# A change to a kernel

A Trainium2 kernel in raw Bass. Each change is traced through the code before it is run; then its result is given, and at the end why.

## The inputs

From the reference program:

~~~python
kernel_name = 'mk_cond_seq_d1_seqx_r2_49be34'
~~~

The reference program's inputs, by name, type and shape:

~~~text
x: float32 [2, 2048, 512]
cond_1024: float32 [2, 512]
L0_cond_norm_g: float32 [512]
L0_cond_norm_b: float32 [512]
L0_cond_Wq: float32 [512, 512]
L0_cond_bq: float32 [512]
L0_cond_Wk: float32 [512, 512]
L0_cond_bk: float32 [512]
L0_cond_Wv: float32 [512, 512]
L0_cond_bv: float32 [512]
L0_cond_emb_W: float32 [512, 1024]
L0_cond_emb_b: float32 [1024]
L0_cond_sn_g: float32 [512]
L0_cond_sn_b: float32 [512]
L0_cond_out_W: float32 [512, 512]
L0_cond_out_b: float32 [512]
~~~

## The kernel

This version passes the check below. Parts that the changes do not touch are left out, as marked.

~~~python
import math
from contextlib import ExitStack
import concourse.bass as bass
from concourse import mybir
F32 = mybir.dt.float32
F16 = mybir.dt.float16
I32 = mybir.dt.int32
ALU = mybir.AluOpType
ACT = mybir.ActivationFunctionType
AX = mybir.AxisListType
P = 128
HEADS = 16
# ... lines 13 to 21 left out
def linear_attention_block(nc, x, cond, norm_g, norm_b, Wq, bq, Wk, bk, Wv, bv, emb_W, emb_b,
                           sn_g, sn_b, out_W, out_b, out):
    B, T, D = x.shape
# ... lines 25 to 27 left out
    NP = T // (2 * P)
# ... lines 29 to 36 left out
    with ExitStack() as ctx:
# ... lines 38 to 72 left out
        k_all = sb("k_all", [P, NP, 2, D])
# ... lines 74 to 81 left out
        acc = sb("acc", [P, 2, D])
        m_col = sb("m_col", [P, C])
        m_diag = sb("m_diag", [P, C, P])
        m_row = m_diag[:, :, :].rearrange("p j c -> p (j c)")
        ek = sb("ek", [P, 2, 2, D])
        ekh, ekl = (x_in[:, n, :, :].rearrange("p u c -> p (u c)").bitcast(F16)
# ... lines 88 to 101 left out
        gT = ek[:, :, :, :].rearrange("p a u c -> p (a u) c")
        y_sb = ek
        spare = k_all[:, :, :, :].rearrange("p i u c -> p (i u c)")
        PAIR = 2 * D
        t_sb = spare[:, 0:PAIR].rearrange("p (u c) -> p u c", u=2)
        sT = spare[:, PAIR:2 * PAIR].bitcast(F16).rearrange("p (s u j c) -> p s u j c", s=2, u=2, j=C)
        fo = spare[:, 2 * PAIR:4 * PAIR].rearrange("p (a u c) -> p a u c", a=2, u=2)
        xr = spare[:, 4 * PAIR:8 * PAIR].rearrange("p (a u c) -> p a u c", a=4, u=2)
        wk_raw, wo_raw = (spare[:, n * C * D:(n + 1) * C * D].rearrange("p (j n) -> p j n", j=C) for n in range(2))
        wq_raw = wk_raw
        SNG, SNB, OUTB, COND, EMBB, EMB = 3, 4, 5, 6, 7, 9
        emb_a = ek[:, :, :, :].rearrange("p a u c -> p (a u) c").rearrange("p (j h) c -> p j (h c)", h=2)
        emb_b2 = q_sb[:, :, :, :].rearrange("p a u c -> p (a u) c").rearrange("p (j h) c -> p j (h c)", h=2)
        scratch = nc.dram_tensor("rows_scratch", [B, 4 * D], F32, kind="Internal").ap()
        ps = ctx.enter_context(nc.psum_tensor("ps", [P, 8, D], F32))
        ps16 = ps[:, :, :].bitcast(F16)
        Q_BANK, K_BANK, EQT_BANK, Y_BANK, OUT_BANK, ST_BANK = 0, 2, 2, 4, 6, 7
        G_BANK, M_BANK, CTX_BANK = 2, 6, 6
        names = """prm_in bias_in rows_in x_in_done wk_in wq_in wv_in wo_in emb_in const_ready prm_T cols_ready
            silu_ready silu2_ready emb_done emb_kept scr_out wide_in stat_ready statT stat_max_done
# ... lines 122 to 128 stand in the diff
        S = {n: sem(n) for n in names}
        block = ctx.enter_context(nc.Block())
        def starts(g, n):
            return isinstance(g, int) and g < n
        def ahead(i, g, u, n):
            return i + (u + n) // 2, g + (u + n) // 2, (u + n) % 2
        def lives(i):
            return not isinstance(i, int) or 0 <= i < NP
        def over_tiles(eng, b, peel, step):
            first = b * NP
            for u in range(-1, 2 * peel):
                step(u // 2, first + u // 2, u % 2)
            with eng.Fori(peel, NP - 3) as i:
                for u in range(2):
                    step(i, i + first, u)
        def over_pairs(eng, b, peel, end, step):
            first = b * NP
            peeled = peel if b == 0 else 0
            for i in range(peeled):
                step(i, first + i)
            with eng.Fori(peeled, end) as i:
                step(i, i + first)
        @block.sync
        def _(sp):
            sp.dma_start(x_in[:, 0, :, :], x_v[0]).then_inc(S["x_in_done"], 16)
            sp.dma_start(wk_raw, chunked(Wk)).then_inc(S["wk_in"], 16)
            for n in range(1, 4):
                sp.wait_ge(S["x_in_done"], 16 * n)
                sp.dma_start(x_in[:, n, :, :], x_v[n]).then_inc(S["x_in_done"], 16)
            sp.dma_start(emb_a, chunked(emb_W)[:, 0:2, :]).then_inc(S["emb_in"], 16)
            sp.dma_start(emb_b2, chunked(emb_W)[:, 2:4, :]).then_inc(S["emb_in"], 16)
            sp.dma_start(wv[:, :, :], chunked(Wv)).then_inc(S["wv_in"], 16)
            def load_x(g):
                sp.wait_ge(S["x_in_done"], 16 * g)
                if not starts(g, 4):
                    sp.wait_ge(S["z_ready"], 2 * g - 6)
                sp.dma_start(x_in[:, g % 4, :, :], x_v[g]).then_inc(S["x_in_done"], 16)
            def load_residual(g):
                if not starts(g, 1):
                    sp.wait_ge(S["xr_in"], 16 * g)
                sp.dma_start(xr[:, g % 4, :, :], x_v[g]).then_inc(S["xr_in"], 16)
            def store(g):
                if not starts(g, 1):
                    sp.wait_ge(S["stored"], 16 * g)
                sp.wait_ge(S["out_ready"], 2 * g + 2)
                sp.dma_start(out_v[g], fo[:, g % 2, :, :]).then_inc(S["stored"], 16)
            for b in range(B):
                first = b * NP
                for i in range(4 if b == 0 else 6, NP):
                    load_x(first + i)
                if b + 1 < B:
# ... lines 180 to 185 stand in the diff
                    sp.dma_start(wo_raw, chunked(out_W)).then_inc(S["wo_in"], 16)
                    sp.wait_ge(S["bound_diag"], 1)
                    sp.dma_start(scratch.rearrange("b (r n) -> b r n", n=D), wide[0:B, 3:7, :]).then_inc(S["scr_out"], 16)
                    sp.wait_ge(S["scr_out"], 16)
                    sp.dma_start(wide[:, 3:NB, :].rearrange("p n c -> p (n c)"),
                                 scratch.rearrange("b r -> (b r)").rearrange("(o r) -> o r", o=1)
                                 .broadcast_to([P, 4 * B * D])).then_inc(S["wide_in"], 16)
                sp.wait_ge(S["ksub_done"], first + NP)
                for i in range(4):
                    load_residual(first + i)
                def step(i, g):
                    store(g)
                    load_residual(g + 4)
                if b + 1 < B:
                    sp.wait_ge(S["g_pair"], first + NP)
                    load_x(first + NP + 2)
# ... lines 202 to 204 left out
                over_pairs(sp, b, 1, NP - 4, step)
                for i in range(NP - 4, NP):
                    store(first + i)
            sp.wait_ge(S["stored"], 16 * B * NP)
        @block.gpsimd
        def _(pool):
# ... lines 211 to 217 left out
            def low_z(g, i):
                pool.wait_ge(S["zh_ready"], g + 1)
                pool.tensor_tensor(zl[:, bass.ts(i, 2), :], z_sb[:, g % 2, :, :], zh[:, bass.ts(i, 2), :],
                                   ALU.subtract).then_inc(S["zl_ready"], 1)
            def modulation_rows():
# ... lines 223 to 229 left out
                link(1, wide[0:B, EMB:EMB + 2, :], wide[0:B, EMB:EMB + 2, :], wide[0:B, EMBB:EMBB + 2, :], ALU.add)
                link(2, row(EMB), row(EMB), ones[0:B, 0:1].broadcast_to([B, D]), ALU.add)
                link(3, row(SNG), row(SNG), row(EMB), ALU.mult)
                link(4, row(SNB), row(SNB), row(EMB), ALU.mult)
                link(5, row(SNB), row(SNB), row(EMB + 1), ALU.add)
                link(6, row(OUTB), row(OUTB), row(COND), ALU.mult)
            def sub_max(g, i):
                if not starts(g, 2):
                    pool.wait_ge(S["s_done"], g - 1)
                    pool.wait_ge(S["ekl_ready"], g - 1)
                pool.tensor_tensor(ek[:, g % 2, :, :], k_all[:, i, :, :],
                                   m_row.rearrange("p (o c) -> p o c", o=1).broadcast_to([P, 2, D]),
                                   ALU.subtract).then_inc(S["ksub_done"], 1)
            def split_low(w, raw, n):
                pool.wait_ge(S["w_high"], n)
                pool.tensor_tensor(w[:, 1, :, :], raw, w[:, 0, :, :], ALU.subtract).then_inc(S["w_ready"], 1)
            def sub_q_max(g, u):
# ... lines 247 to 249 left out
                pool.tensor_tensor(q, q, m.broadcast_to([P, HEADS, DH]), ALU.subtract).then_inc(S["qsub_done"], 1)
# ... lines 251 to 254 left out
            def residual(g, u, b):
                pool.wait_ge(S["xr_in"], 16 * g + 16)
                r = xr[:, g % 4, u, :]
                pool.tensor_tensor(r, r, batch_row(GOB, b), ALU.add).then_inc(S["xg_ready"], 1)
            def add_residual(g, u, b):
# ... lines 260 to 262 left out
                pool.wait_ge(S["wide_in"], 16)
                pool.wait_ge(S["gated"], 2 * g + u + 1)
                pool.wait_ge(S["xg_ready"], 2 * g + u + 1)
                pool.tensor_tensor(fo[:, g % 2, u, :], fo[:, g % 2, u, :], xr[:, g % 4, u, :],
                                   ALU.add).then_inc(S["out_ready"], 1)
            for b in range(B):
                first = b * NP
                if b == 0:
                    for n in range(3):
                        low_z(n, n)
                    pool.memset(acc[:, :, :], LOWEST).then_inc(S["acc_cleared"], 1)
                with pool.Fori(3, NP) as i:
                    low_z(i + first, i)
                pool.wait_ge(S["kT_done"], b + 1)
                pool.memset(acc[:, :, :], 0.0).then_inc(S["acc_cleared"], 1)
                pool.wait_ge(S["mrow_ready"], b + 1)
                if b > 0:
# ... lines 280 to 286 stand in the diff
                        sub_max(first + i, i)
                        if i == 3:
                            modulation_rows()
                        if i in (5, 7):
                            low_z(first + NP + i // 2 - 2, i // 2 - 2)
                        if i == 6:
                            split_low(wq, wq_raw, 1)
                if b == 0:
                    split_low(wo, wo_raw, 2)
                else:
                    with pool.Fori(2, NP) as i:
                        sub_max(i + first, i)
                for t in range(4):
                    sub_q_max(first + t // 2, t % 2)
                    if t == 0 and b + 1 < B:
                        pool.wait_ge(S["s_sum"], b + 1)
                        pool.memset(acc[:, :, :], LOWEST).then_inc(S["acc_cleared"], 1)
                if b == 0:
                    pool.wait_ge(S["wide_in"], 16)
                def step(i, g, u):
                    i1, g1, u1 = ahead(i, g, u, 1)
                    i4, g4, u4 = ahead(i, g, u, 4)
                    i0, g0, u0 = ahead(i, g, u, -2)
                    if lives(i4) and not (isinstance(i4, int) and i4 < 2):
                        sub_q_max(g4, u4)
                    if lives(i1):
                        modulate(g1, u1, b)
                    if lives(i):
                        residual(g, u, b)
                    if lives(i0):
                        add_residual(g0, u0, b)
# ... lines 318 to 326 stand in the diff
                act.dma_start(prm[n * C:(n + 1) * C, :], rows(v)).then_inc(S["prm_in"], 16)
            act.dma_start(prm[2 * C:NR, :], cond.rearrange("b (j p) -> (b j) p", p=P)).then_inc(S["prm_in"], 16)
            for n, v in enumerate((bk, bq, bv)):
                act.dma_start(wide[0:1, n, :], v.rearrange("(o c) -> o c", o=1)).then_inc(S["bias_in"], 16)
            for n, v in ((SNG, sn_g), (SNB, sn_b), (OUTB, out_b)):
                act.dma_start(wide[0:B, n, :], v.rearrange("(o c) -> o c", o=1).broadcast_to([B, D])
                              ).then_inc(S["rows_in"], 16)
            act.dma_start(wide[0:B, EMBB:EMBB + 2, :].rearrange("b n c -> b (n c)"),
                          emb_b.rearrange("(o c) -> o c", o=1).broadcast_to([B, 2 * D])).then_inc(S["rows_in"], 16)
            act.dma_start(wide[0:B, COND, :], cond).then_inc(S["rows_in"], 16)
            act.wait_ge(S["cols_ready"], 1)
            act.activation(silu_t[:, :], cols[:, 2 * C:NR], ACT.Tanh, scale=0.5).then_inc(S["silu_ready"], 1)
            def keep_out(g, u, b):
                act.wait_ge(S["o_done"], 2 * g + u + 1)
                if u == 0 and not starts(g, 2):
                    act.wait_ge(S["stored"], 16 * g - 16)
                act.activation(fo[:, g % 2, u, :], ps[:, OUT_BANK, :], ACT.Identity,
                               scale=inv_o[:, b:b + 1]).then_inc(S["fin_ready"], 1)
            def normalise_z(g):
                act.wait_ge(S["stat_ready_z"], g + 1)
                if not starts(g, 2):
                    act.wait_ge(S["zl_ready"], g - 1)
                for u in range(2):
                    act.activation(z_sb[:, g % 2, u, :], x_in[:, g % 4, u, :], ACT.Identity,
                                   bias=z_nmr[:, g % 2, u:u + 1],
                                   scale=root[:, g % 2, u:u + 1]).then_inc(S["z_ready"], 1)
            def high_z(g, i):
                act.wait_ge(S["z_ready"], 2 * g + 2)
                act.activation(zh[:, bass.ts(i, 2), :], z_sb[:, g % 2, :, :], ACT.Copy).then_inc(S["zh_ready"], 1)
            def keep_zT(g, i, u):
                if u == 0:
# ... lines 358 to 368 stand in the diff
            def exp_q(g, u):
                act.wait_ge(S["qsub_done"], 2 * g + u + 1)
                q = q_sb[:, g % 2, u, :]
                act.activation(q, q, ACT.Exp).then_inc(S["qexp_done"], 1)
            def keep_eqT(g, u):
                act.wait_ge(S["eqT_done"], 2 * g + u + 1)
                if not starts(g, 1):
                    act.wait_ge(S["y_done"], 2 * g + u - 1)
                act.activation(eqT[:, u, :, :].rearrange("p j c -> p (j c)"), ps[:, EQT_BANK + u, :],
                               ACT.Copy).then_inc(S["eqT_ready"], 1)
            def normalise_y(g, u):
                act.wait_ge(S["ystat_ready"], 2 * g + u + 1)
                y = y_sb[:, g % 2, u, :]
                act.activation(y, y, ACT.Identity, bias=y_nmr[:, g % 2, u:u + 1],
                               scale=y_root[:, g % 2, u:u + 1]).then_inc(S["n_ready"], 1)
            def tanh_h(g, u):
                act.wait_ge(S["cols_ready"], 1)
# ... lines 386 to 393 left out
            def keep_row(n, bank):
                act.wait_ge(S["bias_done"], n + 1)
                act.activation(wide[:, n, :], ps[:, bank, :], ACT.Copy).then_inc(S["bias_ready"], 1)
            def scale_split_high(w, raw, n):
# ... lines 398 to 406 left out
                act.activation(w[:, 0, :, :], raw, ACT.Copy).then_inc(S["w_high"], 1)
            normalise_z(0)
            high_z(0, 0)
# ... lines 410 to 416 left out
            for n in range(1, 3):
                normalise_z(n)
                high_z(n, n)
            for b in range(B):
                first = b * NP
                def step_a(i, g):
                    if not (b > 0 and isinstance(i, int)):
                        for u in range(2):
                            keep_zT(g + 1, i + 1, u)
                    normalise_z(g + 3)
                    high_z(g + 3, i + 3)
                step_a(0, first)
                with act.Fori(1, NP - 3) as i:
                    step_a(i, i + first)
                for i in range(NP - 2, NP):
                    for u in range(2):
                        keep_zT(first + i, i, u)
                if b == 0:
# ... lines 435 to 445 stand in the diff
                        if i == 3:
                            for j in range(C):
                                act.activation(wv[:, j, :], wv[:, j, :], ACT.Identity,
                                               scale=cols[:, j:j + 1]).then_inc(S["wv_ready"], 1)
                        if i == 5:
                            scale_split_high(wq, wq_raw, 1)
                        if i in (4, 6):
                            n = i // 2 - 2
                            normalise_z(first + NP + n)
                            act.wait_ge(S["g_pair"], first + n + 1)
# ... lines 456 to 462 stand in the diff
                    scale_split_high(wo, wo_raw, 2)
                act.wait_ge(S["g_pair"], first + NP)
                act.wait_ge(S["s_done"], first + NP)
                act.activation(gT[:, 0:2, :], ps[:, G_BANK:G_BANK + 2, :], ACT.Copy).then_inc(S["gT_ready"], 1)
                for t in range(3):
                    exp_q(first + t // 2, t % 2)
                def step(i, g, u):
                    i0, g0, u0 = ahead(i, g, u, -1)
                    i9, g9, u9 = ahead(i, g, u, -2)
# ... lines 472 to 482 stand in the diff
                    if lives(i4) and not (isinstance(i4, int) and i4 < 2):
                        exp_q(g4, u4)
                    if lives(i1):
                        tanh_h(g1, u1)
                step(-2, first - 2, 1)
                step(-1, first - 1, 0)
# ... lines 489 to 503 stand in the diff
                return dve.scalar_tensor_tensor(out=tmp, in0=y, scalar=y, in1=half, op0=ALU.mult, op1=ALU.mult)
            def newton_root(y, tmp):
                return dve.scalar_tensor_tensor(out=y, in0=tmp, scalar=-1.5, in1=y, op0=ALU.add, op1=ALU.mult)
            def first_guess(y, half):
                return dve.tensor_scalar(y.bitcast(I32), half.bitcast(I32), -0.5, float(GUESS), ALU.mult, ALU.add)
            def stats_x(g, u):
                dve.wait_ge(S["x_in_done"], 16 * g + 16)
                if not starts(g, 1):
                    dve.wait_ge(S["x_step"], X_STEPS * g - X_STEPS + 2)
                dve.bn_stats(bn6[:, u, :], x_in[:, g % 4, u, :]).then_inc(S["x_stats"], 1)
            def aggregate_x(g):
                if not starts(g, 1):
                    dve.wait_ge(S["stat_ready_z"], g)
                dve.wait_ge(S["x_stats"], 2 * g + 2)
                dve.memset(root_t[:, :], 0.0)
                for u in range(2):
                    dve.bn_aggr(mv[:, u, :], bn6[:, u, :]).then_inc(S["x_step"], 1)
            def halve_x(g):
                dve.wait_ge(S["x_step"], X_STEPS * g + 2)
                dve.tensor_scalar(half_v[:, :], mv[:, :, 1], EPS, 0.5 / Z_SCALE ** 2, ALU.add,
                                  ALU.mult).then_inc(S["x_step"], 1)
            def guess_x(g):
                if not starts(g, 2):
                    dve.wait_ge(S["z_ready"], 2 * g - 2)
                dve.wait_ge(S["x_step"], X_STEPS * g + 3)
                first_guess(root[:, g % 2, :], half_v[:, :]).then_inc(S["x_step"], 1)
            def square_x(g, n):
                dve.wait_ge(S["x_step"], X_STEPS * g + 4 * n + 4)
                for u in range(2):
                    newton_square(root[:, g % 2, u:u + 1], half_v[:, u:u + 1],
                                  root_t[:, u:u + 1]).then_inc(S["x_step"], 1)
            def root_x(g, n):
                dve.wait_ge(S["x_step"], X_STEPS * g + 4 * n + 6)
                for u in range(2):
                    newton_root(root[:, g % 2, u:u + 1], root_t[:, u:u + 1]).then_inc(S["x_step"], 1)
            def finish_x(g):
                dve.wait_ge(S["x_step"], X_STEPS * g + 16)
# ... lines 541 to 556 stand in the diff
                dve.scalar_tensor_tensor(out=k_all[:, i, u, :], in0=ps[:, bank, :], scalar=inv_k[:, 0:1],
                                         in1=kb_row, op0=ALU.mult, op1=ALU.add).then_inc(S["k_ready"], 1)
            def running_max(g, i, u):
                dve.wait_ge(S["k_ready"], 2 * g + u + 1)
                if not starts(g, 1):
                    dve.wait_ge(S["kmax_done"], 2 * g + u - 1)
                dve.tensor_tensor(acc[:, u, :], acc[:, u, :], k_all[:, i, u, :], ALU.max).then_inc(S["kmax_done"], 1)
            def split_ek(g):
                dve.wait_ge(S["ekh_ready"], g + 1)
                if not starts(g, 2):
                    dve.wait_ge(S["g_pair"], g - 1)
                dve.tensor_tensor(ekl[:, g % 2, :, :], ek[:, g % 2, :, :], ekh[:, g % 2, :, :],
                                  ALU.subtract).then_inc(S["ekl_ready"], 1)
                if not starts(g, 1):
                    dve.wait_ge(S["s_done"], g)
                dve.tensor_tensor(acc[:, :, :], acc[:, :, :], ek[:, g % 2, :, :], ALU.add).then_inc(S["s_done"], 1)
            def keep_q(g, u):
# ... lines 574 to 576 left out
                dve.scalar_tensor_tensor(out=q_sb[:, g % 2, u, :], in0=ps[:, Q_BANK + u, :], scalar=inv_q[:, 0:1],
                                         in1=qb_row, op0=ALU.mult, op1=ALU.add).then_inc(S["q_evac"], 1)
# ... lines 579 to 605 left out
            def halve_y(g, u):
                dve.wait_ge(S["y_step"], y_at(g, u) + 1)
                dve.tensor_scalar(y_half_v[:, u:u + 1], y_mv[:, u, 1:2], EPS, 0.5, ALU.add,
# ... lines 609 to 624 left out
            def shift_h(g, u, b):
                dve.wait_ge(S["mul_ready"], 2 * g + u + 1)
                y = y_sb[:, g % 2, u, :]
                dve.tensor_tensor(y, y, batch_row(ADD, b), ALU.add).then_inc(S["h_ready"], 1)
            def silu_h(g, u):
                dve.wait_ge(S["tanh_ready"], 2 * g + u + 1)
                y = y_sb[:, g % 2, u, :]
                dve.scalar_tensor_tensor(out=y, in0=t_sb[:, u, :], scalar=1.0, in1=y, op0=ALU.add,
                                         op1=ALU.mult).then_inc(S["s_ready"], 1)
            def low_s(g, u, b):
                dve.wait_ge(S["sh_ready"], 2 * g + u + 1)
                dve.scalar_tensor_tensor(out=sT[:, 1, u, :, :].rearrange("p j c -> p (j c)"), in0=ps[:, ST_BANK, :],
                                         scalar=top_r[:, 3 + b:4 + b],
                                         in1=sT[:, 0, u, :, :].rearrange("p j c -> p (j c)"), op0=ALU.mult,
                                         op1=ALU.subtract).then_inc(S["sl_ready"], 1)
# ... lines 640 to 644 left out
            front(0)
# ... lines 646 to 649 left out
            dve.scalar_tensor_tensor(out=silu2[:, :], in0=silu_t[:, :], scalar=1.0, in1=cols[:, 2 * C:NR],
                                     op0=ALU.add, op1=ALU.mult).then_inc(S["silu2_ready"], 1)
# ... lines 652 to 677 left out
            for j in range(C):
                dve.wait_ge(S["wk_hi"], j + 1)
                last = dve.scalar_tensor_tensor(out=wk[:, 1, j, :], in0=wk_raw[:, j, :],
                                                scalar=norm_top[:, 0, j:j + 1], in1=wk[:, 0, j, :], op0=ALU.mult,
                                                op1=ALU.subtract)
            last.then_inc(S["wk_ready"], 1)
            for n in range(1, 4):
                front(n)
# ... lines 686 to 691 left out
            def bound_silu():
# ... lines 693 to 695 left out
                link(dve.scalar_tensor_tensor(out=bound[:, 0:1], in0=bound[:, 0:1], scalar=math.sqrt(D) * 1.01,
                                              in1=bound[:, 1:2], op0=ALU.mult, op1=ALU.add))
# ... lines 698 to 707 left out
            for b in range(B):
# ... lines 709 to 735 left out
                    if comes:
                        stats_x(g + 5, 0)
                    if roots:
                        square_x(g + 4, 0)
                    if comes:
                        stats_x(g + 5, 1)
                    if roots:
                        root_x(g + 4, 0)
                        square_x(g + 4, 1)
                        root_x(g + 4, 1)
                dve.wait_ge(S["kT_done"], b + 1)
                dve.tensor_reduce(m_col[:, :], ps[:, M_BANK:M_BANK + 2, :].rearrange("p u (j t) -> p j u t", j=C),
                                  AX.XY, ALU.max).then_inc(S["ctx_step"], 1)
                dve.wait_ge(S["ctx_step"], 6 * b + 1)
                dve.tensor_tensor(m_diag[:, :, :], ident[:, :].rearrange("p (o c) -> p o c", o=1).broadcast_to([P, C, P]),
                                  m_col[:, :].rearrange("p (j o) -> p j o", o=1).broadcast_to([P, C, P]),
# ... lines 752 to 759 stand in the diff
                        split_ek(first + i)
                        if i in (3, 5):
                            front(first + NP + i // 2 - 1)
                        if i == 2:
                            size_weight(1, wq_raw, S["wq_in"], True)
                        elif i == 3:
                            size_all(1)
                        elif i == 4:
                            scale_weight(1, inv_q)
                            size_weight(2, wo_raw, S["wo_in"], False)
                        elif i == 5:
                            size_all(2)
                        elif i == 6:
                            scale_weight(2, None)
                            bound_silu()
                    scale_silu()
                else:
                    with dve.Fori(2, NP) as i:
                        split_ek(i + first)
                if b == 0:
                    dve.wait_ge(S["bias_ready"], 3)
                dve.wait_ge(S["g_pair"], first + NP)
                dve.wait_ge(S["s_done"], first + NP)
                dve.tensor_copy(gT[:, 2:4, :], ps[:, G_BANK + 2:G_BANK + 4, :]).then_inc(S["gT_ready"], 1)
# ... lines 784 to 787 left out
                dve.wait_ge(S["s_sum"], b + 1)
                dve.reciprocal(r_s[:, :], ps[:, CTX_BANK + 1, 0:C]).then_inc(S["ctx_step"], 1)
                dve.wait_ge(S["ctx_step"], 6 * b + 2)
                dve.wait_ge(S["ctx_done"], b + 1)
                for r in range(HC):
# ... lines 793 to 796 left out
                    last.then_inc(S["ctx_step"], 1)
                dve.wait_ge(S["ctx_step"], 6 * b + 6)
                for r in range(HC):
                    q = slice(r * DH, (r + 1) * DH)
                    last = dve.tensor_tensor(
                        ctx_bd[q, :, r, 0:DH], ctx_bd[q, :, r, 0:DH],
                        wide[q, 2, :].rearrange("p (j c) -> p j c", j=C)[:, :, q], ALU.add)
                    last.then_inc(S["ctx_ready"], 1)
                def step(i, g, u):
                    i1, g1, u1 = ahead(i, g, u, 1)
                    i2, g2, u2 = ahead(i, g, u, 2)
                    i3, g3, u3 = ahead(i, g, u, 3)
                    i5, g5, u5 = ahead(i, g, u, 5)
                    i0, g0, u0 = ahead(i, g, u, -1)
                    roots = lives(i2)
                    more_q = lives(i5) and not (isinstance(i5, int) and i5 < 2)
                    if lives(i1):
                        finish_y(g1, u1)
                    if roots:
                        aggregate_y(g2, u2)
                    if lives(i0):
                        low_s(g0, u0, b)
                    if roots:
                        halve_y(g2, u2)
                    if more_q:
                        keep_q(g5, u5)
                    if roots:
                        guess_y(g2, u2)
                    if lives(i1):
                        shift_h(g1, u1, b)
                    if roots:
                        square_y(g2, u2, 0)
                    if more_q:
                        max_q(g5, u5)
                    if roots:
                        root_y(g2, u2, 0)
                    if lives(i3):
                        invert_sum(g3, u3)
                    if roots:
                        square_y(g2, u2, 1)
                    if lives(i3):
                        keep_y(g3, u3)
                    if roots:
                        root_y(g2, u2, 1)
                    if lives(i1):
                        silu_h(g1, u1)
                    if roots:
                        square_y(g2, u2, 2)
                    if lives(i3):
                        stats_y(g3, u3)
                    if roots:
                        root_y(g2, u2, 2)
                start_q(1)
                start_q(2)
                step(-2, first - 2, 1)
                start_q(3)
# ... lines 853 to 863 stand in the diff
            def three(out_ap, high, low, w, ready=None):
                n = 0
                for s, part in ((0, high), (1, high), (0, low)):
                    for j in range(C):
                        last = pe.matmul(out_ap, part(j), w[:, s, j, :], start=(n == 0), stop=(n == 3 * C - 1))
                        n += 1
                last.then_inc(ready, 1)
            def turn_z(g, i):
                pe.wait_ge(S["zl_ready"], g + 1)
                for u in range(2):
                    for s, z in enumerate((zh, zl)):
                        for j in range(C):
                            last = pe.transpose(ps16[:, Q_BANK + u, (s * C + j) * P:(s * C + j + 1) * P],
                                                z[:, 2 * i + u, j * P:(j + 1) * P], ident16[:, :])
                    last.then_inc(S["t_done"], 1)
            def product_k(g, i, u):
                pe.wait_ge(S["zT_ready"], 2 * g + u + 1)
                if not starts(g, 2):
                    pe.wait_ge(S["k_ready"], 2 * g + u - 3)
                bank = K_BANK + 2 * (g % 2) + u
                three(ps[:, bank, :], lambda j: zT[:, 2 * i + u, 0, j, :], lambda j: zT[:, 2 * i + u, 1, j, :], wk,
                      S["k_done"])
            def product_q(g, i, u):
                if not starts(g, 1):
                    pe.wait_ge(S["q_evac"], 2 * g + u - 1)
# ... lines 889 to 896 stand in the diff
                                             e[:, g % 2, u, :], start=start and u == 0 and n == 0,
                                             stop=stop and u == 1 and n == 2)
                last.then_inc(S["g_pair"], 1)
                return last
            def turn_q(g, a, u):
                pe.wait_ge(S["qexp_done"], 2 * g + u + 1)
                if not starts(g, 1):
                    pe.wait_ge(S["eqT_ready"], 2 * g + u - 1)
                for j in range(C):
                    last = pe.transpose(ps[:, EQT_BANK + u, j * P:(j + 1) * P], q_sb[:, a, u, j * P:(j + 1) * P],
                                        ident[:, :])
                last.then_inc(S["eqT_done"], 1)
            def product_y(g, u):
                pe.wait_ge(S["eqT_ready"], 2 * g + u + 1)
                if not (starts(g, 1) and u == 0):
                    pe.wait_ge(S["y_ready"], 2 * g + u)
# ... lines 913 to 952 left out
            for b in range(B):
# ... lines 954 to 972 left out
                if b == 0:
# ... lines 974 to 981 left out
                    last.then_inc(S["emb_done"], 1)
                else:
                    product_q(first, 0, 0)
                pe.wait_ge(S["kmax_done"], 2 * (first + NP))
                for u in range(2):
                    for j in range(C):
                        last = pe.transpose(ps[:, M_BANK + u, j * P:(j + 1) * P], acc[:, u, j * P:(j + 1) * P],
                                            ident[:, :])
                last.then_inc(S["kT_done"], 1)
                if b > 0:
                    product_q(first, 0, 1)
                pe.wait_ge(S["mdiag_ready"], b + 1)
                pe.matmul(ps[:, M_BANK, :], ones[:, :], m_diag[:, :, :].rearrange("p j c -> p (j c)"), start=True,
                          stop=True).then_inc(S["mrow_done"], 1)
                if b == 0:
                    pe.wait_ge(S["wv_in"], 16)
                    bias_product(2, wv, 7)
# ... lines 999 to 1004 stand in the diff
                        product_g(i, i, False, False)
                        if i == 2:
                            pe.wait_ge(S["bias_ready"], 2)
                            turn_size(1)
                        elif i == 3:
                            spread_size(1)
                            bias_product(1, wq_raw, 6)
                        elif i == 4:
                            turn_size(2)
                        elif i == 5:
                            spread_size(2)
                else:
                    with pe.Fori(1, NP - 1) as i:
                        product_g(i + first, i, False, False)
                product_g(first + NP - 1, NP - 1, False, True)
                if b == 0:
# ... lines 1021 to 1027 left out
                pe.wait_ge(S["s_done"], first + NP)
                pe.wait_ge(S["scales_ready"], 4)
                for j in range(C):
                    for u in range(2):
                        last = pe.matmul(ps[:, CTX_BANK + 1, j:j + 1], acc[:, u, j * P:(j + 1) * P], z256[:, :],
                                         start=(u == 0), stop=(u == 1))
                last.then_inc(S["s_sum"], 1)
                pe.wait_ge(S["gT_ready"], 2 * b + 2)
# ... lines 1036 to 1039 left out
                last.then_inc(S["ctx_done"], 1)
# ... lines 1041 to 1046 left out
                pe.wait_ge(S["ctx_ready"], HC * (b + 1))
# ... lines 1048 to 1054 left out
                def step_c(i, g, a, u):
# ... lines 1056 to 1059 left out
                    if lives(i3):
                        turn_q(g3, a3, u3)
                    if lives(i5):
                        product_q(g5, i5, u5)
                    if lives(i):
                        turn_s(g, a, u)
                    if lives(i3):
                        product_y(g3, u3)
                    if lives(i0):
# ... lines 1069 to 1111 left out
~~~

## The check

Each version is built for the chip and then run in the instruction-level simulator with its race detector on. The run must end, and the outputs must be finite and agree with the reference within bounds. A version can fail by a data race, a semaphore race, a deadlock, NaN or inf, wrong values, a read of memory that it has not written, or a refusal by the build. The simulator fills memory that was never written with NaN and refuses most reads of bytes that still belong to an earlier tile.

## Change 1, to the kernel above

~~~diff
--- before.py
+++ after.py
@@ -122,7 +122,7 @@
             stat_b bias_done bias_ready wk_hi w_scaled w_high wk_ready w_ready wv_ready row_step bound_diag bound_b
             scales_ready setup_step x_stats x_step stat_ready_z z_ready zh_ready zl_ready t_done zT_ready
             k_done k_ready kmax_done kT_done mdiag_ready mrow_done mrow_ready acc_cleared
-            ksub_done exp_done ekh_ready ekl_ready s_done g_pair s_sum gT_ready ctx_done ctx_step ctx_ready
+            ksub_first exp_tile ekh_first ekl_first ksub_done exp_done ekh_ready ekl_ready s_done g_pair s_sum gT_ready ctx_done ctx_step ctx_ready
             q_done q_evac qmax_done qsub_done qexp_done eqT_done eqT_ready y_done y_ready y_stats y_step
             ystat_ready gated n_ready mul_ready h_ready tanh_ready s_ready sT_done sh_ready sl_ready o_done
             fin_ready xr_in xg_ready out_ready stored rq_step""".split()
@@ -180,6 +180,7 @@
                     load_x(first + NP)
                     load_x(first + NP + 1)
                 if b == 0:
+                    sp.wait_ge(S["ksub_first"], 1)
                     sp.wait_ge(S["ksub_done"], 2)
                     sp.dma_start(wq_raw, chunked(Wq)).then_inc(S["wq_in"], 16)
                     sp.wait_ge(S["ksub_done"], 4)
@@ -280,7 +281,8 @@
                     pool.wait_ge(S["ctx_done"], b)
                 if b == 0:
                     pool.wait_ge(S["emb_done"], 1)
-                sub_max(first, 0)
+                pool.tensor_tensor(ek[:, first % 2, 1, :], k_all[:, 0, 1, :], m_row,
+                                   ALU.subtract).then_inc(S["ksub_done"], 1)
                 sub_max(first + 1, 1)
                 if b + 1 < B:
                     for i in range(2, NP):
@@ -318,9 +320,9 @@
                 over_tiles(pool, b, 1, step)
                 for i in range(NP - 3, NP + 1):
                     step(i, first + i, 0)
+                    if i == NP and b + 1 < B:
+                        low_z(first + NP + 2, 2)
                     step(i, first + i, 1)
-                if b + 1 < B:
-                    low_z(first + NP + 2, 2)
         @block.scalar
         def _(act):
             for n, v in enumerate((norm_g, norm_b)):
@@ -358,11 +360,11 @@
                     act.wait_ge(S["t_done"], 2 * g + 2)
                 act.activation(zT[:, 2 * i + u, :, :, :].rearrange("p s j c -> p (s j c)"), ps16[:, Q_BANK + u, :],
                                ACT.Copy).then_inc(S["zT_ready"], 1)
-            def exp_k(g):
+            def exp_k(g, b):
                 act.wait_ge(S["ksub_done"], g + 1)
                 e = ek[:, g % 2, :, :]
                 act.activation(e, e, ACT.Exp).then_inc(S["exp_done"], 1)
-                act.wait_ge(S["exp_done"], g + 1)
+                act.wait_ge(S["exp_done"], g - b)
                 if not starts(g, 2):
                     act.wait_ge(S["g_pair"], g - 1)
                 act.activation(ekh[:, g % 2, :, :], e, ACT.Copy).then_inc(S["ekh_ready"], 1)
@@ -435,11 +437,16 @@
                     act.wait_ge(S["emb_done"], 1)
                     act.activation(wide[0:B, EMB:EMB + 2, :], ps[0:B, K_BANK:K_BANK + 2, :], ACT.Copy,
                                    scale=0.5).then_inc(S["emb_kept"], 1)
-                exp_k(first)
-                exp_k(first + 1)
+                for u, subtracted, high in ((0, S["ksub_first"], S["ekh_first"]), (1, S["ksub_done"], S["ekh_ready"])):
+                    act.wait_ge(subtracted, u * first + (1 - u) * b + 1)
+                    e = ek[:, first % 2, u, :]
+                    act.activation(e, e, ACT.Exp).then_inc(S["exp_tile"], 1)
+                    act.wait_ge(S["exp_tile"], 2 * b + u + 1)
+                    act.activation(ekh[:, first % 2, u, :], e, ACT.Copy).then_inc(high, 1)
+                exp_k(first + 1, b)
                 if b + 1 < B:
                     for i in range(2, NP):
-                        exp_k(first + i)
+                        exp_k(first + i, b)
                         if i == 2:
                             act.wait_ge(S["bias_done"], 2)
                             act.activation(wide[:, 2, :], ps[:, 7, :], ACT.Copy).then_inc(S["bias_ready"], 1)
@@ -456,7 +463,7 @@
                             high_z(first + NP + n, n)
                 else:
                     with act.Fori(2, NP) as i:
-                        exp_k(i + first)
+                        exp_k(i + first, b)
                 if b == 0:
                     act.wait_ge(S["bias_done"], 3)
                     act.activation(wide[:, 1, :], ps[:, 6, :], ACT.Copy).then_inc(S["bias_ready"], 1)
@@ -472,11 +479,14 @@
                     i1, g1, u1 = ahead(i, g, u, 1)
                     i3, g3, u3 = ahead(i, g, u, 3)
                     i4, g4, u4 = ahead(i, g, u, 4)
+                    early = isinstance(i, int) and i < 0
                     if lives(i0):
                         high_s(g0, u0, b)
+                    if lives(i1) and not early:
+                        normalise_y(g1, u1)
                     if lives(i3):
                         keep_eqT(g3, u3)
-                    if lives(i1):
+                    if lives(i1) and early:
                         normalise_y(g1, u1)
                     if lives(i9):
                         keep_out(g9, u9, b)
@@ -489,15 +499,15 @@
                 exp_q(first + 1, 1)
                 over_tiles(act, b, 3, step)
                 for i in range(NP - 3, NP + 1):
+                    step(i, first + i, 0)
                     if b + 1 < B and i in (NP - 2, NP - 1):
                         n = i - (NP - 2)
                         keep_zT(first + NP + n, n, 0)
                         keep_zT(first + NP + n, n, 1)
-                    step(i, first + i, 0)
+                    if i == NP and b + 1 < B:
+                        normalise_z(first + NP + 2)
+                        high_z(first + NP + 2, 2)
                     step(i, first + i, 1)
-                if b + 1 < B:
-                    normalise_z(first + NP + 2)
-                    high_z(first + NP + 2, 2)
         @block.vector
         def _(dve):
             def newton_square(y, half, tmp):
@@ -541,16 +551,20 @@
                 dve.scalar_tensor_tensor(out=z_nmr[:, g % 2, :], in0=mv[:, :, 0], scalar=-1.0,
                                          in1=root[:, g % 2, :], op0=ALU.mult,
                                          op1=ALU.mult).then_inc(S["stat_ready_z"], 1)
-            def front(g):
+            def front_start(g):
                 for u in range(2):
                     stats_x(g, u)
                 aggregate_x(g)
                 halve_x(g)
                 guess_x(g)
+            def front_end(g):
                 for n in range(3):
                     square_x(g, n)
                     root_x(g, n)
                 finish_x(g)
+            def front(g):
+                front_start(g)
+                front_end(g)
             def keep_k(g, i, u):
                 bank = K_BANK + 2 * (g % 2) + u
                 dve.wait_ge(S["k_done"], 2 * g + u + 1)
@@ -752,8 +766,16 @@
                                   ALU.mult).then_inc(S["mdiag_ready"], 1)
                 dve.wait_ge(S["mrow_done"], b + 1)
                 dve.tensor_scalar(m_row, ps[:, M_BANK, :], EK_SHIFT, None, ALU.subtract).then_inc(S["mrow_ready"], 1)
+                dve.wait_ge(S["mrow_ready"], b + 1)
+                dve.wait_ge(*((S["ctx_done"], b) if b > 0 else (S["emb_done"], 1)))
+                dve.tensor_tensor(ek[:, first % 2, 0, :], k_all[:, 0, 0, :], m_row,
+                                  ALU.subtract).then_inc(S["ksub_first"], 1)
                 dve.wait_ge(S["acc_cleared"], 2 * b + 2)
-                split_ek(first)
+                for u, high, low in ((0, S["ekh_first"], S["ekl_first"]), (1, S["ekh_ready"], S["ekl_ready"])):
+                    dve.wait_ge(high, u * first + (1 - u) * b + 1)
+                    dve.tensor_tensor(ekl[:, first % 2, u, :], ek[:, first % 2, u, :], ekh[:, first % 2, u, :],
+                                      ALU.subtract).then_inc(low, 1)
+                dve.tensor_tensor(acc[:, :, :], acc[:, :, :], ek[:, first % 2, :, :], ALU.add).then_inc(S["s_done"], 1)
                 split_ek(first + 1)
                 if b + 1 < B:
                     for i in range(2, NP):
@@ -853,11 +875,12 @@
                 step(-1, first - 1, 0)
                 over_tiles(dve, b, 2, step)
                 for i in range(NP - 3, NP):
-                    step(i, first + i, 0)
-                    step(i, first + i, 1)
+                    for u in range(2):
+                        step(i, first + i, u)
+                        if i == NP - 1 and b + 1 < B:
+                            (front_start, front_end)[u](first + NP + 2)
                 low_s(first + NP - 1, 1, b)
                 if b + 1 < B:
-                    front(first + NP + 2)
                     front(first + NP + 3)
         @block.tensor
         def _(pe):
@@ -889,8 +912,9 @@
                 three(ps[:, Q_BANK + u, :], lambda j: zT[:, 2 * i + u, 0, j, :], lambda j: zT[:, 2 * i + u, 1, j, :],
                       wq, S["q_done"])
             def product_g(g, i, start, stop):
-                pe.wait_ge(S["ekl_ready"], g + 1)
                 for u in range(2):
+                    if not (start and u == 0):
+                        pe.wait_ge(S["ekl_ready"], g + 1)
                     for c in range(C):
                         for n, (z, e) in enumerate(((zh, ekh), (zh, ekl), (zl, ekh))):
                             last = pe.matmul(ps[:, G_BANK + c, :], z[:, 2 * i + u, c * P:(c + 1) * P],
@@ -999,6 +1023,7 @@
                 pe.wait_ge(S["k_ready"], 2 * (first + NP))
                 if b == 0:
                     pe.wait_ge(S["emb_kept"], 1)
+                pe.wait_ge(S["ekl_first"], b + 1)
                 product_g(first, 0, True, False)
                 if b == 0:
                     for i in range(1, NP - 1):
~~~

### Trace

1. Hunks in order.
 - The names list gains `ksub_first exp_tile ekh_first ekl_first`.
 - SP waits on `ksub_first` before loading `wq_raw`.
 - Pool subtracts only half u=1 of tile `first`.
 - Pool's `low_z(first+NP+2, 2)` moves between the two `i == NP` steps.
 - `exp_k` takes `b` and waits for `exp_done` at `g - b`.
 - ACT handles tile `first` in halves on `ek`, `ekh`.
 - ACT's `normalise_y` moves before `keep_eqT` when i >= 0.
 - ACT's `keep_zT` of the next batch moves behind `step(i, ., 0)`, and its normalise/high of `first+NP+2` moves between the last two steps.
 - DVE splits `front` into two functions.
 - DVE subtracts half 0 and splits `ekl` by halves.
 - DVE puts the two parts of `front(first+NP+2)` around `step(NP-1, ., 1)`.
 - PE waits on `ekl_first`, then on `ekl_ready` at u=1.

2. NP is 8 if `xr`, which ends at 8*PAIR, fills `spare` of NP*PAIR. NP is even in any case, since `NP = T // (2 * P)` with T = 2048. Counts follow.
 - `ksub_done`: Pool adds one for half 1 and one per later tile, so NP per batch. `sub_max(first+1)` still yields first+2.
 - `ksub_first`: one per batch. ACT's threshold `u*first+(1-u)*b+1` gives b+1 at u=0 and first+1 at u=1.
 - `exp_tile`: two per batch against 2b+u+1.
 - `exp_done`: NP-1 per batch. For g=1, b=0 the own increment makes 1 and the wait is 1. For g=NP+1, b=1 the count is (NP-1)+1=NP and the wait is NP. In the middle, g=5, b=0 gives 5 against 5.
 - `ekh_ready` and `ekl_ready`: NP per batch. `ekh_first` and `ekl_first`: one per batch, against b+1.

 Each of these semaphores has a single incrementing engine, so different increments cannot meet one wait.

3. Does DVE's new write of `ek[:, first%2, 0, :]` hit live bytes? In batch 0 these bytes are `emb_a`, read by PE. DVE waits `emb_done` 1, the same guard Pool has. In batch 1 they are `y_sb[:, 0, 0]` and `gT`. The `gT` reads end at `ctx_done`, which DVE waits for at b. The last y tile in the slot is read by PE's `turn_s`, and DVE's `low_s` waits `sh_ready`, which follows `sT_done`, so the read is over. Pool's and ACT's uses of y came before DVE's own `silu_h`.

4. Are its inputs ready? `m_row` is DVE's own output; the Trainium skill warns that a same-engine read after write needs a semaphore. `dve.wait_ge(S["mrow_ready"], b + 1)` supplies it. `k_all[:, 0, 0, :]` was covered by the `k_ready` wait in `running_max`. Shapes are [P, D] on all three operands, all in SBUF, legal for DVE and for Pool's half. Both engines only read `m_row` together and write different halves of `ek`.

5. Is `k_all[:, 0]` overwritten too early? `wq_raw` covers C*D elements, which is k_all slots 0 and 1. SP now waits `ksub_first` 1 and `ksub_done` 2, so both engines' reads are finished. `t_sb` aliases slot 0 and ACT writes it after having waited for both sems. Closed.

6. The removed block in Pool: `sub_max(first, 0)` at b=1 waited `s_done` and `ekl_ready` at NP-1. Pool's replacement writes `ek[:, 0, 1]`. DVE's batch 0 reads precede PE's `s_done` wait at `first + NP`, which precedes `ctx_done`, which Pool waits for. Its y use is behind the PE order leading to `kT_done`, `mrow_done`, `mrow_ready`.

7. The removed `g_pair` waits: ACT's and DVE's first tile at b=1 once waited `g_pair` NP-1 before overwriting `ekh`/`ekl` slot 0. Both engines waited `g_pair` `first + NP` in batch 0 before touching `gT`. The x tiles loaded into the aliased `x_in` slots since then were read by ACT's own `normalise_z`, followed by `high_z`'s `z_ready` wait, and by DVE's stats before `stat_ready_z`. DVE's `ekl` write waits on `ekh_first`, so it is behind ACT's reads. Ordered.

8. The removed `s_done` wait of `split_ek(first)`: the acc add needs Pool's memset, covered by `acc_cleared` 2b+2, and DVE waited `s_done` `first+NP` in batch 0. It reads both halves of `ek`, after `ekh_first` and `ekh_ready`, each behind an `exp_tile` wait on ACT.

9. Next writer of the slot, Pool's `sub_max(first+2)`, waits `s_done` and `ekl_ready` at first+1. The half 0 `ekl` instruction raised only `ekl_first`. It is earlier on DVE, whose queue is strict FIFO, and the later-instruction-covers-earlier form is what `last.then_inc(S["wk_ready"], 1)` relies on. In any case the s_done add comes two vector instructions later and is held on ACT's second half.

10. PE: `ekl_first` b+1 releases u=0, which reads only half 0 of `ekh`, `ekl`, plus `zh`/`zl`. Then u=1 waits `ekl_ready` g+1. The start flag still falls on u=0, n=0 of each bank 2 to 5. `k_ready` and `emb_kept` guard those banks. Bank 6 (`M_BANK`) was evacuated before DVE's `mrow_ready`. No new bank overlap.

11. Can `normalise_y` before `keep_eqT` deadlock? Count tiles t=2g+u. At ACT step t it waits for DVE's `finish_y(t+1)`, the first op of DVE step t. DVE step t-1 needs `keep_y(t+2)`, so PE `product_y(t+2)`, so `eqT_ready(t+2)`, given at ACT step t-1. It also needs tanh(t) and high_s(t-2), both at ACT step t-1, and Pool's modulate(t), fed by normalise_y(t) at ACT step t-1. Nothing needs keep_eqT(t+3). For i<0 the old order stays. No cycle.

12. Epilogue. ACT at i=NP, u=0 does `high_s(NP-1, 1)` and `keep_out(NP-1, 0)`; u=1 does only `keep_out(NP-1, 1)`. The `normalise_z(first+NP+2)` between them needs `stat_ready_z` from `front_end`, which DVE runs after `low_s(NP-1, 0)`, fed by ACT step (NP-1, 1). DVE's final `low_s(NP-1, 1)` needs `high_s(NP-1, 1)`, already issued. Pool's `low_z` waits `zh_ready` NP+3, which ACT issues before its last `keep_out`. No loop forms.

13. `front_start(NP+2)` waits: `x_in_done` is fed by SP's load after `g_pair`; `z_ready` 2NP+2 comes from tile NP, normalised at i=4. Between the halves DVE runs only `low_s`, which touches none of `root`, `root_t`, `half_v`, `mv`. The `x_step` sequence is unchanged.

14. `keep_zT(NP+n)` now follows ACT step (NP-2, 0) or (NP-1, 0). The first needs PE's `turn_q(NP-1, 1)` and earlier work; the second needs `turn_s(NP-2, 1)`. A cycle would need PE to wait on `zT_ready` for tile NP or NP+1 before those. PE's epilogue lines are left out, so this stays an open but small risk.

15. Weighing: counts agree, and each removed wait has a surviving one. The riskiest new access is DVE's write of `ek` half 0, closed by the `ctx_done`/`emb_done` wait and `sT_done` through `low_s`. The residual doubt is the unseen PE placement in step 14. The forecast is a pass.

Verdict before the run: it passes the check (chance of passing: 86 in 100).

### Result

The version passed the check.

## Why change 1 passed

A near version failed with a data race:

~~~text
RaceCondition: Single-core race (core 0)
WRITE(k_all) without proper synchronization with prior op READ(k_all) which is DVE instruction #219, but this WRITE is only synchronized with DVE instructions through #218. The current op is SDMA packets on HWDGE queue of SP (qSPDynamicHW) engines 0,1,2,3,4,5,6,7,8,9,10,11,12,13,14,15 (#14 on engine 0).
Prior Instruction I-2396 : DVE TensorTensor wait:S[emb_done]>=1 out=[dt.float32@ek_set:[[2048, 128], [1, 512]]] in=[dt.float32@k_all_set:[[8192, 128], [1, 512]], dt.float32@m_diag_set:[[512, 128], [1, 512]]] op=AluOpType.subtract  update:S[ksub_first]++1
[cut]
~~~

From that version to this one:

~~~diff
--- before.py
+++ after.py
@@ -181,4 +181,5 @@
                     load_x(first + NP + 1)
                 if b == 0:
+                    sp.wait_ge(S["ksub_first"], 1)
                     sp.wait_ge(S["ksub_done"], 2)
                     sp.dma_start(wq_raw, chunked(Wq)).then_inc(S["wq_in"], 16)
~~~

The easiest place to break is the `k_all` reuse. `wq_raw` is the first C*D = 2048 elements of `spare`, which are tiles 0 and 1 of `k_all` at 1024 each.

Before the change, Pool alone made the subtract reads of both tiles (DVE's `running_max` reads come earlier, before `kT_done`), and `sp.wait_ge(S["ksub_done"], 2)` covered those reads. Now DVE reads `k_all[:, 0, 0, :]` and increments only `ksub_first`. Pool's half of tile 0 and its tile 1 bring `ksub_done` to 2 without DVE. `sub_max(first + 1, 1)` has no wait in batch 0, so nothing carries DVE's progress past `mrow_ready` to SP. `sp.wait_ge(S["ksub_first"], 1)` supplies the order.

The near version lacks only that line. Its message names the pair: the SP-queue write of `k_all` against I-2396, the DVE subtract with `update:S[ksub_first]++1`. That read is DVE instruction #219, and the write is ordered only through #218, likely the `m_row` evacuation behind `mrow_ready`. The DMA is likely the `wq_raw` load, since its destination and the missing wait fit.

The deciding rule comes from the message and the code: a DMA overwrite must be ordered, by a wait or an explicit drain, after the compute reads of every engine that read the bytes. The DMA page agrees that any semaphore wait happens on the issuing sequencer before dispatch. The near version on a chip was not run.

The trace in hindsight. The forecast was right. Step 5 decided it: it asked whether `k_all[:, 0]` is overwritten too early and closed that with both SP waits, exactly the pair the near version lacks one of.

The message's 8192 elements per partition give NP = 8192 / 1024 = 8, as step 2 inferred. The `exp_done` thresholds recount to 1 at g=1 and 8 at g=9, b=1.

Step 14 rested on PE epilogue lines left out, and the pass settles its deadlock doubt. Steps 3, 7 and 11 lean partly on unprinted waits in `turn_s`, `high_s` and `tanh_h` or on the unprinted `ekh`/`ekl` slots. Step 9 borrows a pattern from the passing code. The simulator accepts these orders; that settles nothing about the chip.

To carry over. When part of a read moves to another engine with its own semaphore, find every later overwrite of the source buffer, DMA reloads through aliases included, and check that it is ordered after both engines' reads, by waits on their counts or through a chain of waits.
